# A change to a kernel

A Trainium2 kernel in raw Bass. Each change is traced through the code before it is run; then its result is given, and at the end why.

## The inputs

From the reference program:

~~~python
kernel_name = 'mk_pixart_seq_d1_seqx_r2_338e10'
~~~

The reference program's inputs, by name, type and shape:

~~~text
x: float32 [1, 4096, 512]
ctx_1024: float32 [1, 3202, 512]
cond_1024: float32 [1, 512]
L0_xcond_Wq: float32 [512, 512]
L0_xcond_bq: float32 [512]
L0_xcond_Wkv: float32 [512, 1024]
L0_xcond_bkv: float32 [1024]
L0_xcond_Wp: float32 [512, 512]
L0_xcond_bp: float32 [512]
L0_xcond_Wss_q: float32 [512, 1024]
L0_xcond_bss_q: float32 [1024]
L0_xcond_Wss_kv: float32 [512, 1024]
L0_xcond_bss_kv: float32 [1024]
~~~

## The kernel

This version passes the check below. Parts that the changes do not touch are left out, as marked.

~~~python
from contextlib import ExitStack
import concourse.bass as bass
from concourse import mybir
P = 128
F32 = mybir.dt.float32
I32 = mybir.dt.int32
ALU = mybir.AluOpType
ACT = mybir.ActivationFunctionType
AX_X = mybir.AxisListType.X
AX_XY = mybir.AxisListType.XY
RMAX = bass.bass_isa.ReduceOp.max
ds = bass.ds
# ... lines 13 to 16 left out
def cross_attention(nc, x, ctx, cond, Wq, bq, Wkv, bkv, Wp, bp, Wss_q, bss_q, Wss_kv, bss_kv, out):
    _, LQ, H = x.shape
    LKV = ctx.shape[1]
    DH = H // NH
    FT = H // P
    HG = P // DH
    NG = NH // HG
    QB = 512
    HB = QB // 2
    NB = LQ // QB
    TPB = QB // P
# ... lines 28 to 31 left out
    KB = -(-LKV // QB)
# ... lines 33 to 40 left out
    x2, ctx2, out2 = x[0], ctx[0], out[0]
# ... lines 42 to 46 left out
    h_dram = nc.dram_tensor("x_normal", [LQ, H], F32).ap()
    r_dram = nc.dram_tensor("l_recip", [NH, LQ], F32).ap()
# ... lines 49 to 59 left out
    def rows_of(h):
        return slice(h * DH, (h + 1) * DH)
    def halves_of(half):
        return slice(half * HB, (half + 1) * HB)
    def attention():
        with ExitStack() as st:
            def sb(name, shape, dt=F32):
                return st.enter_context(nc.sbuf_tensor(name, shape, dt))
            def sem(name):
                return st.enter_context(nc.semaphore(name))
            W = FT * QB
            wq = sb("wq", [P, FT, H])
            wp = sb("wp", [P, NG, H])
            qs = sb("qs", [P, NG, QB])
            xt = sb("xt", [P, FT, QB])
            xin = sb("xin", [P, TPB, H])
            ks = sb("ks", [P, NT * P])
            vg = sb("vg", [P, NT, P])
            kt = sb("kt", [P, NG, DH])
# ... lines 79 to 84 stand in the diff
            bss_b = sb("bss_b", [P, 2, HB])
            ss_row = sb("ss_row", [P, 2, HB])
            o_mid = bss_b[:, :, :].rearrange("p a b -> p (a b)")
            ident = sb("ident", [P, P])
# ... lines 89 to 96 left out
            silu_w = sb("silu_w", [P, FT, DH])
            stats = sb("stats", [P, TPB, 6])
            aggr = sb("aggr", [P, TPB, 2])
            var_eps = sb("var_eps", [P, TPB])
            rstd = sb("rstd", [P, TPB])
# ... lines 102 to 117 left out
            o_all = sb("o_all", [P, NG, QB])
            arena = sb("arena", [P, 14 * W])
            def part(i):
                return arena[:, i * W:(i + 1) * W]
            pt = [part(i).rearrange("p (h q) -> p h q", h=HG) for i in range(PR)]
            acc = [part(5 + i).rearrange("p (h q) -> p h q", h=HG) for i in range(2)]
            odd = [part(i).rearrange("p (h q) -> p h q", h=HG) for i in (7, 12)]
# ... lines 125 to 131 stand in the diff
            wss_q = arena[:, 4 * W:6 * W].rearrange("p (t n) -> p t n", t=FT)
            ct = [part(6 + i).rearrange("p (t q) -> p t q", t=FT) for i in range(2)]
            xs = [part(2 + i).rearrange("p (j f) -> p j f", j=TPB) for i in range(4)]
# ... lines 135 to 140 stand in the diff
            cond_in = sem("cond_in")
            bss_in = [sem(f"bss_in{i}") for i in range(2)]
# ... lines 143 to 147 left out
            wq_in = sem("wq_in")
# ... lines 149 to 151 left out
            x_in = sem("x_in")
            stat_step = sem("stat_step")
            rstd_ready = sem("rstd_ready")
            h_ready = sem("h_ready")
            t_ready = sem("t_ready")
            xt_ready = sem("xt_ready")
            kq_done = sem("kq_done")
            kq_taken = sem("kq_taken")
            v_done = sem("v_done")
            v_taken = sem("v_taken")
# ... lines 162 to 175 left out
            job_done = sem("job_done")
            job_taken = sem("job_taken")
# ... lines 178 to 185 left out
            r_in = sem("r_in")
# ... lines 187 to 196 stand in the diff
            part_done = sem("part_done")
            range_step = sem("range_step")
            flag_sum = sem("flag_sum")
# ... lines 200 to 224 stand in the diff
                    for g in range(NG):
                        u = NG * b + g
                        if g == 0:
# ... lines 228 to 239 stand in the diff
                            if b > 0:
# ... lines 241 to 249 left out
            JOBS = schedule()
# ... lines 251 to 254 left out
            def side_bank(u):
                return 7 - u % 2
# ... lines 257 to 585 left out
            with nc.Block() as block:
                @block.sync
                def _(sp):
                    def load_ctx(c):
                        if c >= 2:
                            sp.wait_ge(t_ready, FT * (seq_of(c - 2) + 1))
                        full = 1 if c == KB - 1 else TPB
                        sp.dma_start(cin[c % 2][:, 0:full, :], ctx2[c * QB:c * QB + full * P, :]
# ... lines 594 to 609 stand in the diff
                        if use > 0:
                            sp.wait_ge(xs_out[i], 16 * use)
                        sp.dma_start(xs[i], x2[b * QB:(b + 1) * QB, :].rearrange("(j p) f -> p j f", p=P)
                                     ).then_inc(xs_in[i], 16)
                    def store_stage(b):
                        i, use = stage(b)
                        sp.wait_ge(xs_ready[i], use + 1)
                        sp.dma_start(h_dram[b * QB:(b + 1) * QB, :].rearrange("(j p) f -> p j f", p=P), xs[i]
                                     ).then_inc(xs_out[i], 16)
                    def store_k(c):
                        n = QB if c < KB - 1 else LT
                        sp.wait_ge(kq_taken, kq_before(seq_of(c)) + FT)
                        sp.dma_start(k_dram[:, c * QB:c * QB + n].rearrange("(t p) q -> p t q", p=P),
# ... lines 623 to 629 stand in the diff
# ... lines 630 to 641 left out
                    def stored(c):
                        for par in range(2):
                            n = (c + 2 - par) // 2
                            sp.wait_ge(k_out[par], 16 * n)
                            sp.wait_ge(v_out[par], 16 * (n + (HG if c == KB - 1 and par == c % 2 else 0)))
                    def store_q(b, m):
# ... lines 648 to 654 stand in the diff
                        sp.wait_ge(job_taken, JOB["l", u] + 1)
                        sp.dma_start(l_dram[g * HG:(g + 1) * HG, b * QB:(b + 1) * QB],
                                     l_sb[0:P:DH, :]).then_inc(l_out, 16)
# ... lines 658 to 690 left out
                    def load_r(b, heads):
# ... lines 692 to 695 left out
                        for h in range(HG):
                            src = r_dram[0:heads, b * QB:(b + 1) * QB].rearrange("(g j) q -> j g q", j=HG)[h:h + 1, :, :]
# ... lines 698 to 710 stand in the diff
# ... lines 711 to 715 left out
                    for half in range(2):
                        sp.dma_start(wkv[:, :, half * H:(half + 1) * H],
                                     Wkv[:, half * H:(half + 1) * H].rearrange("(t p) n -> p t n", p=P)
# ... lines 719 to 735 stand in the diff
                        store_q(0, m)
                    for c in range(2, KB):
                        if c + 2 < KB:
                            load_ctx(c + 2)
# ... lines 740 to 768 stand in the diff
                    for b in range(NB):
                        for g in range(NG):
                            u = NG * b + g
# ... lines 772 to 779 stand in the diff
# ... lines 780 to 797 left out
# ... lines 798 to 809 stand in the diff
# ... lines 810 to 851 left out
                def _(pe):
                    def modulation_rows(w, n):
# ... lines 854 to 864 stand in the diff
                        for i in range(2):
# ... lines 866 to 874 stand in the diff
                                pe.wait_ge(xt_ready, FT * (s - 1) + f + 1)
# ... lines 876 to 879 left out
                    def keys_or_queries(s, m):
# ... lines 881 to 885 left out
                        if m == 0:
# ... lines 887 to 893 stand in the diff
                            if m == 0:
                                pe.wait_ge(xt_ready, FT * s + k + 1)
                            mm = nc.tensor.matmul(bank[:, 4 + 2 * (n % 2), 0:width], w[:, k, m * P:(m + 1) * P],
                                                  src[:, k, 0:width], start=(k == 0), stop=(k == FT - 1))
# ... lines 898 to 904 stand in the diff
# ... lines 905 to 931 left out
                    for s in range(N_SEQ):
                        kind, c = SEQ[s]
                        for i in range(FT):
# ... lines 935 to 937 left out
                            if kind == "c" and (c < KB - 1 or i == 0):
# ... lines 939 to 944 stand in the diff
# ... lines 945 to 949 left out
                    def scores(u, t):
                        g = u % NG
                        n = items(u) + 2 * t
                        if u == 0 and t == 0:
                            pe.wait_ge(xt_ready, FT * N_SEQ)
                            pe.wait_ge(kq_taken, KQ_JOBS)
# ... lines 956 to 962 stand in the diff
# ... lines 963 to 982 left out
                    def free(job):
                        if JOB[job] > 0:
                            pe.wait_ge(job_taken, JOB[job])
                        else:
# ... lines 987 to 998 stand in the diff
                    def denominators(u, of, half):
# ... lines 1000 to 1002 left out
                        for h in range(HG):
                            mm = nc.tensor.matmul(bank[rows_of(h), side_bank(u), halves_of(half)], ones[:, :],
                                                  acc[of % 2][:, h, halves_of(half)], start=True, stop=True,
# ... lines 1006 to 1021 stand in the diff
# ... lines 1022 to 1042 left out
                    def first_side(u, b, t):
                        if b > 0:
# ... lines 1045 to 1050 left out
                            if 16 <= t < 20:
# ... lines 1052 to 1060 stand in the diff
                            if 1 <= t < 5:
# ... lines 1062 to 1119 left out
                def _(act):
                    act.wait_ge(cond_in, 16)
# ... lines 1122 to 1133 stand in the diff
                    def modulate(s):
                        kind, c = SEQ[s]
# ... lines 1136 to 1148 stand in the diff
                        width = LT if kind == "c" and c == KB - 1 else QB
                        act.wait_ge(kq_done, n + 1)
# ... lines 1151 to 1161 left out
                    for s in range(N_SEQ):
                        for i in range(FT):
# ... lines 1164 to 1169 stand in the diff
                            act.wait_ge(consts, 6)
# ... lines 1171 to 1179 left out
                    def weights(u, t):
                        b, g = divmod(u, NG)
                        act.wait_ge(s_ready, items(u) + 2 * t + 1)
                        if NT * u + t - PR >= 0:
# ... lines 1184 to 1186 left out
                            else:
# ... lines 1188 to 1194 stand in the diff
                            if pair == 1:
                                act.wait_ge(s_ready, n + 1)
                            nc.scalar.activation(pt[t % PR][:, 2 * pair:2 * pair + 2, :], bank[:, first:first + 2, :],
                                                 ACT.Exp, scale=SCALE, bias=shift[:, g:g + 1]).then_inc(e_done, 1)
                    def finished(job):
                        act.wait_ge(job_done, DONE[job] + 1)
# ... lines 1201 to 1207 stand in the diff
                        if of > 0:
                            act.wait_ge(l_out, 16 * of)
                        nc.scalar.activation(l_sb[:, :], bank[:, side_bank(u), :], ACT.Copy).then_inc(job_taken, 1)
                    def take_tail(u, b):
                        finished(("p", b))
                        if b > 0:
# ... lines 1214 to 1224 stand in the diff
                            act.wait_ge(y_out[j], 16 * b)
# ... lines 1226 to 1234 left out
                    for u in range(UNITS):
                        b, g = divmod(u, NG)
                        for t in range(NT):
# ... lines 1238 to 1240 left out
                            if g == 0:
                                if b > 0 and t == 5:
                                    take_queries(u, b, 3, 0)
                                if b > 0 and t == 7:
# ... lines 1245 to 1256 stand in the diff
                                    take_output(u, b - 1, 0, 1)
# ... lines 1258 to 1276 left out
                def _(dve):
# ... lines 1278 to 1292 left out
                    def deviation(tiles, n):
# ... lines 1294 to 1296 left out
                        for j in tiles:
                            i = nc.vector.bn_aggr(aggr[:, j, :], stats[:, j, :])
# ... lines 1299 to 1306 stand in the diff
                        src = xin if kind == "x" else cin[c % 2]
# ... lines 1308 to 1313 left out
                        statistics(src, tiles, n)
# ... lines 1315 to 1339 stand in the diff
                    def modulation(w, n):
                        dve.wait_ge(v_done, n + 1)
# ... lines 1342 to 1353 stand in the diff
                        if c == KB - 1:
# ... lines 1355 to 1375 left out
                    take_values(1)
# ... lines 1377 to 1397 stand in the diff
                        if b > 0:
# ... lines 1399 to 1419 left out
                    def divide(b, groups):
                        dve.wait_ge(r_in, 16 * HG * (b + 1))
                        dve.wait_ge(tail_added, TAIL * (NG * b + groups))
                        if b > 0:
                            dve.wait_ge(job_done, DONE[y_last(b - 1, TPB - 1)] + 1)
                        for k in range(groups):
# ... lines 1426 to 1451 stand in the diff
                        if b > 0 and g == 1 and t == 17:
                            add_residual(b - 1, 1)
                        if b == NB - 1 and g == NG - 1:
                            if t == 10:
# ... lines 1456 to 1462 stand in the diff
# ... lines 1463 to 1511 left out
# ... lines 1512 to 1518 stand in the diff
# ... lines 1519 to 1523 left out
def kernel(**inputs):
# ... lines 1525 to 1530 left out
    for name in _INS:
        a = _np.ascontiguousarray(inputs[name])
        arrays[f"in_{name}_dram"] = a
        args.append(nc.dram_tensor(f"in_{name}_dram", a.shape, _mybir.dt.from_np(a.dtype), kind="ExternalInput").ap())
    shape = tuple(inputs['x'].shape)
    args.append(nc.dram_tensor("out_dram", shape, _mybir.dt.float32, kind="ExternalOutput").ap())
# ... lines 1537 to 1539 left out
~~~

## The check

Each version is built for the chip and then run in the instruction-level simulator with its race detector on. The run must end, and the outputs must be finite and agree with the reference within bounds. A version can fail by a data race, a semaphore race, a deadlock, NaN or inf, wrong values, a read of memory that it has not written, or a refusal by the build. The simulator fills memory that was never written with NaN and refuses most reads of bytes that still belong to an earlier tile.

## Change 1, to the kernel above

~~~diff
--- before.py
+++ after.py
@@ -79,6 +79,7 @@
             vt = sb("vt", [P, NG, TAIL])
             mod = sb("mod", [P, 2, 2 * FT])
             bq_c = sb("bq_c", [P, FT])
+            bq_in = sb("bq_in", [P, FT])
             bk_c = sb("bk_c", [P, FT])
             bv_b = sb("bv_b", [P, H])
             bp_b = sb("bp_b", [P, H])
@@ -125,7 +126,7 @@
             acc2 = odd[0]
             on = part(8).rearrange("p (g q) -> p g q", g=NG)
             r_b = part(9).rearrange("p (g q) -> p g q", g=NG)
-            xy = part(10).rearrange("p (j f) -> p j f", j=TPB)
+            xy = [part(i).rearrange("p (j f) -> p j f", j=TPB) for i in (10, 13)]
             y_sb = part(11).rearrange("p (j f) -> p j f", j=TPB)
             wkv = arena[:, 0:2 * W].rearrange("p (t n) -> p t n", t=FT)
             wss_kv = arena[:, 2 * W:4 * W].rearrange("p (t n) -> p t n", t=FT)
@@ -135,6 +136,8 @@
             cin = [part(8 + i).rearrange("p (j f) -> p j f", j=TPB) for i in range(2)]
             k_st = [part(10 + i).rearrange("p (t q) -> p t q", t=FT) for i in range(2)]
             v_st = [part(12 + i).rearrange("p (j f) -> p j f", j=TPB) for i in range(2)]
+            x_quarters = xin[:, :, :].rearrange("p j f -> p (j f)").rearrange("p (k t f) -> p k t f", t=FT, f=DH)
+            x_turned = xt[:, :, :].rearrange("p t (k q) -> p k t q", q=DH)
             bank = st.enter_context(nc.psum_tensor("bank", [P, 8, 512], F32))
             consts = sem("consts")
             fills = sem("fills")
@@ -187,10 +190,10 @@
             on_ready = sem("on_ready")
             xy_in = sem("xy_in")
             xy_ready = sem("xy_ready")
-            xl_in = sem("xl_in")
             y_added = sem("y_added")
             y_out = [sem(f"y_out{j}") for j in range(TPB)]
-            x_ready = sem("x_ready")
+            turned = sem("turned")
+            wq_scaled = sem("wq_scaled")
             xs_in = [sem(f"xs_in{i}") for i in range(4)]
             xs_ready = [sem(f"xs_ready{i}") for i in range(4)]
             xs_out = [sem(f"xs_out{i}") for i in range(4)]
@@ -200,25 +203,37 @@
             SEQ = [("c", 0), ("c", 1), ("x", 0)] + [("c", c) for c in range(2, KB)]
             N_SEQ = len(SEQ)
             SAMPLE_AFTER = 2
-            NORMS = [("s", 0), ("s", 1), ("s", 2), ("s", 3), ("s", 4), ("x", 2), ("s", 5), ("x", 3), ("s", 6), ("x", 4), ("x", 5),
-                     ("s", 7), ("x", 6), ("x", 7), ("x", 1)]
+            NORMS = [("s", 0), ("s", 1), ("s", 2), ("s", 3), ("s", 4), ("x", 1), ("s", 5), ("x", 2), ("s", 6), ("x", 3), ("x", 4),
+                     ("s", 7), ("x", 5), ("x", 6), ("x", 7)]
             NORM = {item: n for n, item in enumerate(NORMS)}
+            def mod_cols(row, c):
+                half = row[:, c // 2 * H:(c // 2 + 1) * H].rearrange("p (r t f) -> p t r f", r=HG, t=FT)
+                return half[:, 2 * (c % 2):2 * (c % 2) + 2, :, :]
             def stage(b):
-                return (b - 2) % 4, (b - 2) // 4
+                return (b - 1) % 4, (b - 1) // 4
             def seq_of(c):
                 return c if c < 2 else c + 1
             def kq_before(s):
                 return FT * s
             def v_before(s):
                 kind, c = SEQ[s]
-                done = 2 + (2 if s >= 1 else 0)
+                done = 2 + (2 if s >= 1 else 0) + (1 if s >= 2 else 0)
                 for k, n in SEQ[:s]:
                     if k == "c":
                         done += TPB
                 return done
             KQ_JOBS = FT * N_SEQ
-            V_JOBS = 2 + 2 + TPB * (KB - 1) + 2
+            V_JOBS = 2 + 2 + 1 + TPB * (KB - 1) + 2
+            BIAS_JOB = v_before(1) + 2
+            def v_job(s, j):
+                return v_before(s) + j + (1 if s == 1 and j >= 2 else 0)
             OUT_CUTS = (0, 176, 344, QB)
+            def q_parts(m):
+                return 3 if m == NG - 1 else 2
+            def q_cols(m, i):
+                return slice(OUT_CUTS[i], OUT_CUTS[i + 1]) if m == NG - 1 else halves_of(i)
+            def q_last(b, m):
+                return "q", b, m, q_parts(m) - 1
             def schedule():
                 jobs = []
                 for b in range(NB):
@@ -228,12 +243,8 @@
                             if b > 0:
                                 jobs.append(("q", b, 3, 0))
                                 jobs.append(("l", u - 1))
-                                jobs.append(("q", b, 3, 1))
-                            if b + 1 < NB:
-                                jobs.append(("x", b + 1, 0))
+                                jobs.extend(("q", b, 3, i) for i in range(1, q_parts(3)))
                             jobs.append(("p", b))
-                            if b + 1 < NB:
-                                jobs.extend(("x", b + 1, f) for f in range(1, FT))
                             if b > 0:
                                 jobs.extend(("y", b - 1, 0, i) for i in range(2))
                         else:
@@ -594,16 +605,17 @@
                                      .rearrange("(j p) f -> p j f", p=P)).then_inc(c_in[c % 2], 16)
                         if c == KB - 1:
                             sp.dma_start(cin[c % 2][0:TAIL, 1, :], ctx2[NT * P:LKV, :]).then_inc(c_in[c % 2], 16)
-                    def load_x(b):
+                    def load_quarters(b):
+                        i, use = stage(b)
                         if b == 1:
-                            sp.wait_ge(t_ready, FT * (2 + 1))
-                        elif b >= 2:
-                            i, use = stage(b)
-                            sp.wait_ge(job_done, DONE["x", b - 1, FT - 1] + 1)
-                            sp.wait_ge(xs_out[i], 16 * (use + 1))
-                        src = x2 if b < 2 else h_dram
-                        sp.dma_start(xin[:, :, :], src[b * QB:(b + 1) * QB, :].rearrange("(j p) f -> p j f", p=P)
-                                     ).then_inc(x_in, 16)
+                            sp.wait_ge(h_ready, 3)
+                        else:
+                            sp.wait_ge(turned, b - 1)
+                        sp.wait_ge(xs_out[i], 16 * (use + 1))
+                        for r in range(HG):
+                            src = h_dram[b * QB:(b + 1) * QB, r * P:(r + 1) * P]
+                            sp.dma_start(xin[rows_of(r), :, :].rearrange("p j f -> p (j f)").rearrange("p (k f) -> p k f", f=P),
+                                         src.rearrange("(k p) f -> p k f", p=DH)).then_inc(x_in, 16)
                     def load_stage(b):
                         i, use = stage(b)
                         sp.wait_ge(v_done, 1 if i < 2 else v_before(1) - 1)
@@ -623,7 +635,7 @@
                                      k_st[c % 2][:, :, 0:n]).then_inc(k_out[c % 2], 16)
                     def store_v(c):
                         full = TPB if c < KB - 1 else 1
-                        sp.wait_ge(v_taken, v_before(seq_of(c)) + (TPB if c < KB - 1 else 2))
+                        sp.wait_ge(v_taken, v_job(seq_of(c), full - 1) + (1 if c < KB - 1 else 2))
                         sp.dma_start(v_dram[c * QB:c * QB + full * P, :].rearrange("(j p) f -> p j f", p=P),
                                      v_st[c % 2][:, 0:full, :]).then_inc(v_out[c % 2], 16)
                         if c == KB - 1:
@@ -648,7 +660,7 @@
                         if b == 0:
                             sp.wait_ge(kq_taken, kq_before(2) + m + 1)
                         else:
-                            sp.wait_ge(job_taken, JOB["q", b, m, 1] + 1)
+                            sp.wait_ge(job_taken, JOB[q_last(b, m)] + 1)
                         sp.dma_start(q_dram[m * P:(m + 1) * P, b * QB:(b + 1) * QB], qs[:, m, :]).then_inc(q_out[m], 16)
                     def store_l(u):
                         b, g = divmod(u, NG)
@@ -698,13 +710,10 @@
                             sp.dma_start(r_b[rows_of(h), 0:groups, :],
                                          src.broadcast_to([DH, groups, QB])).then_inc(r_in, 16)
                     def load_xy(b):
-                        if b == NB - 1:
-                            sp.wait_ge(job_done, DONE["x", b, FT - 1] + 1)
-                        elif b > 0:
-                            sp.wait_ge(y_added, TPB * b)
-                        dst = xin if b == NB - 1 else xy
-                        sp.dma_start(dst[:, :, :], x2[b * QB:(b + 1) * QB, :].rearrange("(j p) f -> p j f", p=P)
-                                     ).then_inc(xl_in if b == NB - 1 else xy_in, 16)
+                        if b > 1:
+                            sp.wait_ge(y_added, TPB * (b - 1))
+                        sp.dma_start(xy[b % 2][:, :, :], x2[b * QB:(b + 1) * QB, :].rearrange("(j p) f -> p j f", p=P)
+                                     ).then_inc(xy_in, 16)
                     def store_y(b, j):
                         sp.wait_ge(y_added, TPB * b + j + 1)
                         sp.dma_start(out2[b * QB + j * P:b * QB + (j + 1) * P, :], y_sb[:, j, :]).then_inc(y_out[j], 16)
@@ -719,17 +728,18 @@
                                      ).then_inc(wkv_in[half], 16)
                     load_ctx(1)
                     sp.dma_start(wss_q, Wss_q.rearrange("(t p) n -> p t n", p=P)).then_inc(wss_in[0], 16)
-                    load_x(0)
-                    sp.dma_start(wq[:, :, :], Wq.rearrange("(t p) n -> p t n", p=P)).then_inc(wq_in, 16)
+                    sp.dma_start(xin[:, :, :], x2[0:QB, :].rearrange("(j p) f -> p j f", p=P)).then_inc(x_in, 16)
+                    for r in range(HG):
+                        sp.dma_start(wq[rows_of(r), :, :], Wq[r * P:(r + 1) * P, :].rearrange("(t p) n -> p t n", p=DH)
+                                     ).then_inc(wq_in, 16)
                     load_ctx(2)
                     sp.dma_start(wp[:, :, :], Wp.rearrange("(g p) n -> p g n", p=P)).then_inc(wp_in, 16)
                     sp.dma_start(bp_b[:, :], bp.rearrange("(a n) -> a n", a=1).broadcast_to([P, H])).then_inc(bp_in, 16)
                     load_ctx(3)
                     store_k(0)
                     store_v(0)
-                    load_x(1)
+                    load_stage(1)
                     load_stage(2)
-                    load_stage(3)
                     store_k(1)
                     store_v(1)
                     for m in range(NG):
@@ -740,29 +750,32 @@
                         store_k(c)
                         store_v(c)
                         if c == 2:
-                            store_stage(2)
+                            store_stage(1)
+                            load_stage(3)
                             load_stage(4)
-                            load_stage(5)
                             stored(1)
                             load_kv(0, 0)
                         if c == 3:
-                            store_stage(3)
-                            load_stage(6)
+                            store_stage(2)
+                            load_stage(5)
                             stored(2)
                             load_kv(0, 1)
+                            load_stage(6)
+                        if c == 4:
+                            store_stage(3)
+                            store_stage(4)
                             load_stage(7)
-                        if c == 4:
-                            store_stage(4)
-                            store_stage(5)
                             stored(3)
                             load_kv(0, 2)
                         if c == 5:
+                            store_stage(5)
                             store_stage(6)
-                            store_stage(7)
                             stored(4)
                             load_kv(0, 3)
+                    store_stage(7)
                     stored(KB - 1)
                     load_kv(0, 4)
+                    load_quarters(1)
                     for k in range(TAIL):
                         sp.dma_start(vt[:, :, k], v_dram[NT * P + k, :].rearrange("(g p) -> p g", p=P),
                                      allow_slow_non_contiguous=True).then_inc(vt_in, 16)
@@ -772,8 +785,6 @@
                             more = u + 1 < UNITS
                             if u > 0:
                                 load_kv(u, NC - 1)
-                            if g == 0 and b > 0:
-                                load_xy(b - 1)
                             if more:
                                 load_kv(u + 1, 0)
                             if g == 1 and b > 0:
@@ -798,12 +809,12 @@
                             if more:
                                 load_kv(u + 1, 2)
                             load_tail(u)
-                            if g == 0 and b + 2 < NB:
-                                load_x(b + 2)
+                            if g == 1:
+                                load_xy(b)
+                            if g == 1 and b + 2 < NB:
+                                load_quarters(b + 2)
                             if g > 0 and b > 0:
                                 store_y(b - 1, g)
-                            if g == 0 and b == NB - 1:
-                                load_xy(b)
                             if more:
                                 load_kv(u + 1, 3)
                             if g > 0 and b + 1 < NB:
@@ -854,11 +865,14 @@
                         pe.wait_ge(wss_in[w], 16)
                         if n > 1:
                             pe.wait_ge(v_taken, n - 1)
-                        src = wss_kv if w == 1 else wss_q
                         for k in range(FT):
                             for c in range(HG):
-                                mm = nc.tensor.matmul(bank[rows_of(c), 5 + 2 * (n % 2), 0:HB], silu_w[:, k, :],
-                                                      src[:, k, c * HB:(c + 1) * HB], start=(k == 0), stop=(k == FT - 1))
+                                out = bank[rows_of(c), 5 + 2 * (n % 2), 0:HB]
+                                src = wss_kv[:, k, c * HB:(c + 1) * HB]
+                                if w == 0:
+                                    out = out.rearrange("p (t r f) -> p t r f", t=2, r=HG)
+                                    src = mod_cols(wss_q[:, k, :], c)
+                                mm = nc.tensor.matmul(out, silu_w[:, k, :], src, start=(k == 0), stop=(k == FT - 1))
                         mm.then_inc(v_done, 1)
                     def modulation_columns(w, n):
                         pe.wait_ge(v_taken, n)
@@ -866,9 +880,17 @@
                             mm = nc.tensor.matmul(bank[:, 5 + 2 * (n % 2), i:2 * FT:2], ss_row[:, w, i * P:(i + 1) * P],
                                                   ident[:, 0:P:DH], start=True, stop=True)
                         mm.then_inc(v_done, 1)
+                    def query_bias():
+                        pe.wait_ge(wq_in, 16 * HG)
+                        pe.wait_ge(v_taken, BIAS_JOB - 1)
+                        for m in range(NG):
+                            for k in range(FT):
+                                mm = nc.tensor.matmul(bank[:, 5 + 2 * (BIAS_JOB % 2), m:m + 1], wq[:, k, m * P:(m + 1) * P],
+                                                      mod[:, 0, FT + k:FT + k + 1], start=(k == 0), stop=(k == FT - 1))
+                        mm.then_inc(v_done, 1)
                     def transposes(s):
                         kind, c = SEQ[s]
-                        src = xin if kind == "x" else cin[c % 2]
+                        src = o_all if kind == "x" else cin[c % 2]
                         pe.wait_ge(h_ready, s + 1)
                         for f in range(FT):
                             if s > 0:
@@ -887,7 +909,7 @@
                             if s == 0:
                                 pe.wait_ge(wkv_in[0], 16)
                             if kind == "x":
-                                pe.wait_ge(wq_in, 16)
+                                pe.wait_ge(wq_scaled, 1)
                         if n >= 2:
                             pe.wait_ge(kq_taken, n - 1)
                         for k in range(FT):
@@ -898,7 +920,7 @@
                         mm.then_inc(kq_done, 1)
                     def values(s, j):
                         c = SEQ[s][1]
-                        n = v_before(s) + j
+                        n = v_job(s, j)
                         if s == 0 and j == 0:
                             pe.wait_ge(wkv_in[1], 16)
                         pe.wait_ge(v_taken, n - 1)
@@ -939,6 +961,8 @@
                                 values(s, i)
                             if kind == "c" and c == KB - 1 and i == 1:
                                 value_tail(s)
+                            if s == 1 and i == 1:
+                                query_bias()
                             if i == 1 and s + 1 < N_SEQ:
                                 if s == SAMPLE_AFTER + 1:
                                     pe.wait_ge(sample_max, NG)
@@ -956,7 +980,7 @@
                         if u == 0 and t == 1:
                             pe.wait_ge(v_taken, V_JOBS)
                         if t == 0 and u >= NG:
-                            pe.wait_ge(job_taken, JOB["q", u // NG, g, 1] + 1)
+                            pe.wait_ge(job_taken, JOB[q_last(u // NG, g)] + 1)
                         if t % CT == 0:
                             pe.wait_ge(k_in[t // CT], 32 * (u + 1))
                         for pair in range(2):
@@ -987,12 +1011,15 @@
                             pe.wait_ge(v_taken, V_JOBS)
                     def project_queries(u, b, m, half, k):
                         job = ("q", b, m, half)
+                        cols = q_cols(m, half)
                         if k == 0:
                             free(job)
+                        if k == 0 and m == 0 and half == 0:
+                            pe.wait_ge(turned, b)
                         for c in range(HG):
                             col = m * P + c * DH
-                            mm = nc.tensor.matmul(bank[rows_of(c), side_bank(u), halves_of(half)], wq[:, k, col:col + DH],
-                                                  xt[:, k, halves_of(half)], start=(k == 0), stop=(k == FT - 1),
+                            mm = nc.tensor.matmul(bank[rows_of(c), side_bank(u), cols], wq[:, k, col:col + DH],
+                                                  xt[:, k, cols], start=(k == 0), stop=(k == FT - 1),
                                                   skip_group_check=True)
                         if k == FT - 1:
                             mm.then_inc(job_done, 1)
@@ -1006,16 +1033,6 @@
                                                   skip_group_check=True)
                         if half == 1:
                             mm.then_inc(job_done, 1)
-                    def turn_queries(u, b, f):
-                        free(("x", b, f))
-                        if f == 0 and b == 1:
-                            pe.wait_ge(x_ready, 1)
-                        if f == 0 and b > 1:
-                            pe.wait_ge(x_in, 16 * (b + 1))
-                        for j in range(TPB):
-                            mm = nc.tensor.transpose(bank[:, side_bank(u), j * P:(j + 1) * P],
-                                                     xin[:, j, f * P:(f + 1) * P], ident[:, :])
-                        mm.then_inc(job_done, 1)
                     def tail_scores(u, b):
                         free(("p", b))
                         if b == 0:
@@ -1052,9 +1069,9 @@
                                 output(u, b - 1, 0, 0, t - 16)
                             if 20 <= t < 24:
                                 output(u, b - 1, 0, 1, t - 20)
-                        if b + 1 < NB and t in (11, 13, 14, 15):
-                            turn_queries(u, b + 1, max(t - 12, 0))
-                        if t == 12:
+                        if b > 0 and 11 <= t < 15:
+                            project_queries(u, b, 3, 2, t - 11)
+                        if t == 15:
                             tail_scores(u, b)
                     def later_side(u, b, g, t):
                         if b > 0:
@@ -1122,12 +1139,18 @@
                     nc.scalar.activation(silu_e[:, :], cond_c[:, :], ACT.Exp, scale=-1.0).then_inc(silu_step, 1)
                     for w, bias in ((1, bss_kv), (0, bss_q)):
                         for c in range(HG):
-                            act.dma_start(bss_b[rows_of(c), w, :],
-                                          bias[c * HB:(c + 1) * HB].rearrange("(a n) -> a n", a=1)
-                                          .broadcast_to([DH, HB])).then_inc(bss_in[w], 16)
+                            row = bias.rearrange("(a n) -> a n", a=1)
+                            if w == 1:
+                                act.dma_start(bss_b[rows_of(c), w, :], row[:, c * HB:(c + 1) * HB].broadcast_to([DH, HB])
+                                              ).then_inc(bss_in[w], 16)
+                            else:
+                                for t in range(2):
+                                    act.dma_start(bss_b[rows_of(c), w, t * P:(t + 1) * P].rearrange("p (r f) -> p r f", r=HG),
+                                                  mod_cols(row, c)[:, t, :, :].broadcast_to([DH, HG, DH])
+                                                  ).then_inc(bss_in[w], 16)
                     act.dma_start(bk_c[:, :], bkv[0:H].rearrange("(t p) -> p t", p=P),
                                   allow_slow_non_contiguous=True).then_inc(bias_in, 16)
-                    act.dma_start(bq_c[:, :], bq.rearrange("(t p) -> p t", p=P),
+                    act.dma_start(bq_in[:, :], bq.rearrange("(t p) -> p t", p=P),
                                   allow_slow_non_contiguous=True).then_inc(bias_in, 16)
                     act.dma_start(bv_b[:, :], bkv[H:2 * H].rearrange("(a n) -> a n", a=1)
                                   .broadcast_to([P, H])).then_inc(bias_in, 16)
@@ -1136,13 +1159,21 @@
                         w = 1 if kind == "c" else 0
                         dst = xt if kind == "x" else ct[c % 2]
                         width = QB if c < KB - 1 else 2 * P
-                        if s == 0 or kind == "x":
-                            act.wait_ge(v_taken, 2 if w == 1 else v_before(1))
+                        if s == 0:
+                            act.wait_ge(v_taken, 2)
                         for f in range(FT):
                             act.wait_ge(t_ready, FT * s + f + 1)
+                            if kind == "x":
+                                nc.scalar.activation(dst[:, f, :], bank[:, f, :], ACT.Copy).then_inc(xt_ready, 1)
+                                continue
                             nc.scalar.activation(dst[:, f, 0:width], bank[:, f, 0:width], ACT.Identity,
                                                  scale=mod[:, w, f:f + 1],
                                                  bias=mod[:, w, FT + f:FT + f + 1]).then_inc(xt_ready, 1)
+                    def scale_queries():
+                        act.wait_ge(v_done, BIAS_JOB + 1)
+                        for k in range(FT):
+                            i = nc.scalar.activation(wq[:, k, :], wq[:, k, :], ACT.Copy, scale=mod[:, 0, k:k + 1])
+                        i.then_inc(wq_scaled, 1)
                     def take_keys_or_queries(s, m):
                         kind, c = SEQ[s]
                         n = kq_before(s) + m
@@ -1164,6 +1195,8 @@
                             take_keys_or_queries(s, i)
                             if i == 1 and s + 1 < N_SEQ:
                                 modulate(s + 1)
+                            if s == 1 and i == 2:
+                                scale_queries()
                         if s == 5:
                             act.wait_ge(group_max, 1)
                             nc.scalar.activation(shift[:, :], g_max[:, :], ACT.Copy, scale=-SCALE).then_inc(shift_ready, 1)
@@ -1188,7 +1221,7 @@
                                 act.wait_ge(p_added, added(u) + add_of(t - PR))
                         if u == 0 and t == 2:
                             for i in range(3):
-                                act.wait_ge(xs_out[i], 32 if i < 2 else 16)
+                                act.wait_ge(xs_out[i], 32)
                         for pair in range(2):
                             n = items(u) + 2 * t + pair
                             first = 2 * (n % RING)
@@ -1201,7 +1234,7 @@
                     def take_queries(u, b, m, half):
                         finished(("q", b, m, half))
                         act.wait_ge(q_out[m], 16 * b)
-                        nc.scalar.activation(qs[:, m, halves_of(half)], bank[:, side_bank(u), halves_of(half)],
+                        nc.scalar.activation(qs[:, m, q_cols(m, half)], bank[:, side_bank(u), q_cols(m, half)],
                                              ACT.Identity, bias=bq_c[:, m:m + 1]).then_inc(job_taken, 1)
                     def take_denominators(u, of):
                         finished(("l", of))
@@ -1214,11 +1247,6 @@
                             act.wait_ge(pt_out, 16 * NG * b)
                         nc.scalar.activation(p_tail[:, :], bank[:, side_bank(u), :], ACT.Exp, scale=SCALE,
                                              bias=shift_t[:, :]).then_inc(job_taken, 1)
-                    def modulate_queries(u, b, f):
-                        finished(("x", b, f))
-                        nc.scalar.activation(xt[:, f, :], bank[:, side_bank(u), :], ACT.Identity,
-                                             scale=mod[:, 0, f:f + 1], bias=mod[:, 0, FT + f:FT + f + 1]
-                                             ).then_inc(job_taken, 1)
                     def take_output(u, b, j, i):
                         finished(("y", b, j, i))
                         if b > 0:
@@ -1245,12 +1273,10 @@
                                     take_denominators(u, u - 1)
                                 if b > 0 and t == 11:
                                     take_queries(u, b, 3, 1)
-                                if b + 1 < NB and t == 12:
-                                    modulate_queries(u, b + 1, 0)
-                                if t == 13:
+                                if b > 0 and t == 15:
+                                    take_queries(u, b, 3, 2)
+                                if t == 16:
                                     take_tail(u, b)
-                                if b + 1 < NB and 14 <= t < 17:
-                                    modulate_queries(u, b + 1, t - 13)
                                 if b > 0 and t == 20:
                                     take_output(u, b - 1, 0, 0)
                                 if b > 0 and t == 24:
@@ -1299,8 +1325,12 @@
                         i.then_inc(stat_step, 1)
                         dve.wait_ge(stat_step, 3 * n + 2)
                         nc.vector.tensor_scalar_add(var_eps[:, :], aggr[:, :, 1], EPS).then_inc(stat_step, 1)
-                    def normalise(src, j):
-                        return nc.vector.tensor_scalar(src[:, j, :], src[:, j, :], aggr[:, j, 0:1], rstd[:, j:j + 1],
+                    def normalise(src, j, dst):
+                        to, rows = dst[:, j, :], src[:, j, :]
+                        if dst is o_all:
+                            to = to.rearrange("p (t r f) -> p r t f", t=FT, r=HG)
+                            rows = rows.rearrange("p (r t f) -> p r t f", t=FT, r=HG)
+                        return nc.vector.tensor_scalar(to, rows, aggr[:, j, 0:1], rstd[:, j:j + 1],
                                                        ALU.subtract, ALU.mult)
                     def prepare(s):
                         kind, c = SEQ[s]
@@ -1315,25 +1345,21 @@
                         deviation(tiles, n)
                         dve.wait_ge(rstd_ready, n + 1)
                         for j in tiles:
-                            i = normalise(src, j)
+                            i = normalise(src, j, o_all if kind == "x" else src)
                         i.then_inc(h_ready, 1)
                     def prepare_rows(b):
                         n = NORM["x", b]
-                        if b == 1:
-                            dve.wait_ge(x_in, 32)
-                            src, ready = xin, x_ready
-                        else:
-                            i, use = stage(b)
-                            dve.wait_ge(xs_in[i], 16 * (use + 1))
-                            src, ready = xs[i], xs_ready[i]
+                        i, use = stage(b)
+                        dve.wait_ge(xs_in[i], 16 * (use + 1))
+                        src, ready = xs[i], xs_ready[i]
                         statistics(src, range(TPB), n)
                         deviation(range(TPB), n)
                         dve.wait_ge(rstd_ready, n + 1)
                         for j in range(TPB):
-                            i = normalise(src, j)
+                            i = normalise(src, j, src)
                         i.then_inc(ready, 1)
                     def modulation_row(w, n):
-                        dve.wait_ge(bss_in[w], 16 * HG)
+                        dve.wait_ge(bss_in[w], 16 * HG * (2 - w))
                         dve.wait_ge(v_done, n + 1)
                         nc.vector.tensor_tensor(ss_row[:, w, :], bank[:, 5 + 2 * (n % 2), 0:HB], bss_b[:, w, :], ALU.add
                                                 ).then_inc(v_taken, 1)
@@ -1342,12 +1368,18 @@
                         src = bank[:, 5 + 2 * (n % 2), 0:2 * FT]
                         nc.vector.tensor_scalar_add(mod[:, w, 0:FT], src[:, 0:FT], 1.0)
                         nc.vector.tensor_copy(mod[:, w, FT:2 * FT], src[:, FT:2 * FT]).then_inc(v_taken, 1)
+                    def query_bias():
+                        dve.wait_ge(v_done, BIAS_JOB + 1)
+                        nc.vector.tensor_tensor(bq_c[:, :], bank[:, 5 + 2 * (BIAS_JOB % 2), 0:NG], bq_in[:, :], ALU.add
+                                                ).then_inc(v_taken, 1)
                     def take_values(s):
                         c = SEQ[s][1]
                         if c >= 2:
                             dve.wait_ge(v_out[c % 2], 16 * (c // 2))
                         for j in range(TPB if c < KB - 1 else 1):
-                            n = v_before(s) + j
+                            n = v_job(s, j)
+                            if n == BIAS_JOB + 1:
+                                query_bias()
                             dve.wait_ge(v_done, n + 1)
                             nc.vector.tensor_tensor(v_st[c % 2][:, j, :], bank[:, 5 + 2 * (n % 2), :], bv_b[:, :],
                                                     ALU.add).then_inc(v_taken, 1)
@@ -1377,21 +1409,21 @@
                     prepare(3)
                     prepare(4)
                     sample_maxima()
-                    prepare_rows(2)
+                    prepare_rows(1)
                     for s in range(3, N_SEQ):
                         take_values(s)
                         if s + 2 < N_SEQ:
                             prepare(s + 2)
                         if s == 3:
+                            prepare_rows(2)
+                        if s == 4:
                             prepare_rows(3)
-                        if s == 4:
                             prepare_rows(4)
+                        if s == 5:
                             prepare_rows(5)
-                        if s == 5:
                             prepare_rows(6)
+                        if s == 6:
                             prepare_rows(7)
-                        if s == 6:
-                            prepare_rows(1)
                     def invert(b, heads):
                         rows = slice(0, heads * P // NH)
                         dve.wait_ge(l_in, 16 * (1 + TAIL) * (b + 1))
@@ -1426,26 +1458,30 @@
                             nc.vector.tensor_tensor(on[:, k, :], o_all[:, k, :], r_b[:, k, :], ALU.mult
                                                     ).then_inc(on_ready, 1)
                     def add_bias(b):
-                        if b == NB - 1:
-                            dve.wait_ge(xl_in, 16)
-                        else:
-                            dve.wait_ge(xy_in, 16 * (b + 1))
+                        dve.wait_ge(xy_in, 16 * (b + 1))
                         dve.wait_ge(bp_in, 16)
-                        rows = xin if b == NB - 1 else xy
+                        rows = xy[b % 2]
                         nc.vector.tensor_tensor(rows[:, :, :], rows[:, :, :], bp_b[:, :].unsqueeze(1).broadcast_to([P, TPB, H]),
                                                 ALU.add).then_inc(xy_ready, 1)
                     def add_residual(b, j):
                         dve.wait_ge(job_taken, JOB[y_last(b, j)] + 1)
                         dve.wait_ge(xy_ready, b + 1)
-                        nc.vector.tensor_tensor(y_sb[:, j, :], y_sb[:, j, :], xy[:, j, :], ALU.add).then_inc(y_added, 1)
+                        nc.vector.tensor_tensor(y_sb[:, j, :], y_sb[:, j, :], xy[b % 2][:, j, :], ALU.add).then_inc(y_added, 1)
+                    def turn_queries(b):
+                        dve.wait_ge(x_in, 16 + 16 * HG * b)
+                        if b == 1:
+                            dve.wait_ge(kq_done, kq_before(3))
+                        else:
+                            dve.wait_ge(job_done, DONE[q_last(b - 1, NG - 1)] + 1)
+                        nc.vector.transpose(x_turned, x_quarters).then_inc(turned, 1)
                     def first_side(b, t):
+                        if b + 1 < NB and t == 18:
+                            turn_queries(b + 1)
                         if b > 0:
                             if t == 10:
                                 invert(b - 1, NH)
                             if t == 14:
                                 divide(b - 1, NG)
-                            if t == 20:
-                                add_bias(b - 1)
                     def later_side(b, g, t):
                         if b > 0 and t == (3 if g == 1 else 17):
                             add_residual(b - 1, 0 if g == 1 else g)
@@ -1456,7 +1492,7 @@
                                 invert(b, NH - HG)
                             if t == 15:
                                 divide(b, NG - 1)
-                        if b == NB - 1 and g == 2 and t == 10:
+                        if g == 2 and t == 10:
                             add_bias(b)
                     for u in range(UNITS):
                         b, g = divmod(u, NG)
@@ -1512,7 +1548,7 @@
                     nc.vector.tensor_tensor(l_ok[:, 2:3], l_ok[:, 0:1], l_ok[:, 1:2], ALU.mult).then_inc(range_step, 1)
                     for j in range(TPB):
                         dve.wait_ge(part_done, j + 1)
-                        nc.vector.tensor_tensor(y_sb[:, j, :], bank[:, j, :], xin[:, j, :], ALU.add).then_inc(y_added, 1)
+                        nc.vector.tensor_tensor(y_sb[:, j, :], bank[:, j, :], xy[(NB - 1) % 2][:, j, :], ALU.add).then_inc(y_added, 1)
                     dve.wait_ge(flag_sum, 1)
                     nc.vector.tensor_scalar(flag[:, :], bank[0:1, 7, 0:1], P - 0.5, None, ALU.is_lt).then_inc(flag_ready, 1)
                     with again(dve):
~~~

### Trace

1. Hunks in order.
- Buffers: `bq_in` [P, FT] is added. `xy` becomes parts 10 and 13. Views `x_quarters` (xin) and `x_turned` (xt) appear.
- Semaphores: `xl_in` and `x_ready` go; `turned` and `wq_scaled` come.
- `NORMS`, `stage`, `v_before` and `V_JOBS` change; `mod_cols`, `BIAS_JOB`, `v_job`, `q_parts`, `q_cols` and `q_last` are new. The "x" jobs leave the schedule.
- SP: `load_quarters`, reordered stages, permuted `wq` load, new `load_xy` placement.
- PE: permuted modulation row, `query_bias`, transposes from `o_all`, third part of q(b,3), tail at t=15.
- ACT: permuted bias DMAs, plain copy to `xt`, `scale_queries`, shifted takes.
- DVE: `normalise` with a destination, `query_bias`, stage reorder, `turn_queries`, `xy[b % 2]`.

2. Sizes. `NORMS` has s=0..7 and x=1..7, so N_SEQ=8, KB=7, NB=8. `mod_cols` with HG=4 and DH=32 implies FT=4 and H=512. One part is W=2048 floats. The only new SBUF is `bq_in`, 16 bytes of data per partition; the total cannot be formed.

3. Does the feature permutation agree everywhere? `wq[rows_of(r)]` takes rows r*128+t*32+p, so partition 32r+p, tile t holds feature 128r+32t+p. `mod_cols` puts feature 128r+32t+f at position 128t+32r+f. Chunk c gives scale or shift by c//2 and tiles 2(c%2), +1. `modulation_columns` writes column 2c+i from chunk c, half i: c=1 gives scale tiles 2, 3; c=2 gives shift tiles 0, 1. `normalise` into `o_all` uses the same order, so the PE transpose lands it on partition 32r+f. All four agree.

4. Bias DMAs: for w=0 there are 4*2 of them, 128 in all. `16 * HG * (2 - w)` gives 128, and 64 for w=1. The shapes [32,4,32] match.

5. V job numbers. Values(0) are 2..5; 6 and 7 fit the query modulation; `v_before(1)`=8. Values(1) are 8, 9, then 11, 12; `BIAS_JOB`=10; `v_before(2)`=13. `V_JOBS`=31, and `v_before(7)`=29 plus 2 agrees. `store_v` waits 13 for c=1 and 31 for c=6. PE order is values(1,1), `query_bias`, transposes(2), values(1,2). DVE order calls `query_bias` when n==11. The orders match.

6. Bias job hazards. Job 10 uses bank 5, last used by job 8; `pe.wait_ge(v_taken, BIAS_JOB - 1)` is 9, so job 8 is taken. It also covers job 7, which wrote `mod`. Four groups share bank 5, each finished before the next start; by the PSUM page of the Trainium skill a first matmul clears bits and not data, so earlier columns survive. `wq_in` reaches 64 from four DMAs issued before `load_ctx(2)`.

7. Does `scale_queries` overwrite `wq` while PE reads it? `act.wait_ge(v_done, BIAS_JOB + 1)` is 11, after the last bias matmul. PE reads `wq` again only past `pe.wait_ge(wq_scaled, 1)`. The bias thus uses raw weights and q uses scaled ones: Wq^T(shift)+bq plus (scale*Wq)^T h. The math holds. In place elementwise, a per-partition scale: ACTIVATE takes such a pointer operand.

8. `bq_c` is now written by DVE and read by ACT at s=2 with no direct wait on v_taken. PE's values(1,3) is n=12 and waits v_taken>=11, which is exactly the bias taken. The s=2 queries follow on PE, and ACT waits their `kq_done`. Ordered. The write of `bq_in` counts on `bias_in`; its wait lies in left-out lines, with the number of DMAs unchanged.

9. Can the prologue deadlock? PE's transposes(2) wait h_ready 3. If `prepare(2)` followed `take_values(1)`, jobs 11 and 12 would already have blocked the earlier version, so it precedes. ACT takes keys(1,2), then scales; PE has issued job 10 well before. No cycle.

10. Stages: b=1..7 map to i=0,1,2,3,0,1,2. SP at c=2 stores 1, loads 3 and 4; at c=3 stores 2, loads 5 and 6; at c=4 stores 3 and 4, loads 7. DVE does rows 1 before s=3, 2 after, 3 and 4 at s=4, 5 and 6 at s=5, 7 at s=6. Rows 5 and 6 need SP through c=3, which needs only `take_values(4)`. Rows 7 needs SP at c=4, after `take_values(5)`. `prepare(7)` needs `load_ctx(6)`, issued at the head of c=4. All advance. The s/x pattern of `NORMS` is unchanged, matching any rstd loop by position. xs[0..2] are each stored twice, as `xs_out[i], 32` states; xs[3], part 5, once as before.

11. `load_quarters(1)` overwrites `xin`. Its readers are now only DVE; h_ready 3 closes them. `xs_out[0]`>=16 closes the DRAM write of x_normal. For b=5 it waits 32, the second store. Later loads wait `turned` b-1. x_in is 16+64b, and each load starts only after the former was awaited, so no increments mix.

12. Turning: xin[32r+p, k*128+t*32+f] = h[32k+p, 128r+32t+f]. A 32x32 block transpose, which the VectorE page states is done independently per block, gives xt[32r+f, t, 32k+q]. That is the layout of step 3. Input and output are both [P,16,4,32], in SBUF, separate. The Trainium skill does not say whether a four-dimensional pattern or fp32 is accepted.

13. xt hazards. `turn_queries(1)` waits kq_done 12, the last s=2 query. `turn_queries(2)` waits job q(1,3,2), which PE does at t=11..14 of unit 4; DVE turns at t=18 there. The last is turn(7) in b=6. PE's q(b,0,0) waits turned>=b. Closed both ways.

14. Side jobs for b>0: q30, l, q31, q32, p, y. PE starts q32 at t=11 while ACT takes q31 at t=11; p at 15 with q32 taken at 15; y at 16 with p taken at 16. The same zero lag existed for the x jobs. Columns 0:176, 176:344, 344:512 tile QB. If SP held r loads behind p, DVE at t=14 would wait on ACT t=16, which needs adds only to t=11; no cycle. `store_q` and `scores` use `q_last`.

15. `xy`: part 10 was k_st[0], part 13 v_st[1]; `stored(KB - 1)` precedes both loads. No listed arena view uses 13 afterwards. `load_xy(b)` waits y_added 4(b-1), all of block b-2, the last user of that half. `add_bias(b)` at g=2 follows the load at g=1 and precedes every residual. Could xy_in mix two loads? SP reaches block b+1 only behind score progress, which depends on DVE past that bias. The final add reads xy[1], loaded for b=7.

16. `o_all` before the loop: its other setup users, if any, are left out. Attention writes it only after s=2 is finished.

17. Weighing: no fault stands. The riskiest new access is the turn into `xt`, closed by `dve.wait_ge(job_done, DONE[q_last(b - 1, NG - 1)] + 1)`. Residual risk sits in the operand rules for the transpose and in left-out lines using `xin` or `o_all`. The forecast is that the version passes.

Verdict before the run: it passes the check (chance of passing: 80 in 100).

### Result

The version passed the check. It also gave the right result on a Trainium2 chip.

## Why change 1 passed

A near version failed with a data race:

~~~text
RaceCondition: Single-core race (core 0)
WRITE(arena) without proper synchronization with prior op READ(arena) that updates v_out1 to 16, but this WRITE only waited on v_out1 >= 0. The prior op is SDMA packets on HWDGE queue of SP (qSPDynamicHW) engines 0,1,2,3,4,5,6,7,8,9,10,11,12,13,14,15 (#24 on engine 0).
Prior Instruction I-84 :  SP DMACopy wait:S[v_taken]>=12 out=[dt.float32@v_full_set+262144:[[512, 128], [65536, 4], [1, 512]]] in=[dt.float32@arena_set+26624:[[28672, 128], [512, 4], [1, 512]]] queue=qSPDynamicHW mode=Copy oob_is_err=True cce_op=AluOpType.bypass single_packet=False ant_dge_precooked=True  update:S[v_out1]+=16
[cut]
~~~

From that version to this one:

~~~diff
--- before.py
+++ after.py
@@ -636,5 +636,5 @@
                     def store_v(c):
                         full = TPB if c < KB - 1 else 1
-                        sp.wait_ge(v_taken, v_before(seq_of(c)) + (TPB if c < KB - 1 else 2))
+                        sp.wait_ge(v_taken, v_job(seq_of(c), full - 1) + (1 if c < KB - 1 else 2))
                         sp.dma_start(v_dram[c * QB:c * QB + full * P, :].rearrange("(j p) f -> p j f", p=P),
                                      v_st[c % 2][:, 0:full, :]).then_inc(v_out[c % 2], 16)
~~~

The place that could most easily break is the store of `v_st[1]`. The inserted bias job is `BIAS_JOB` = 8 + 2 = 10, and it falls inside the values of `("c", 1)`. Those four values are therefore jobs 8, 9, 11 and 12. The last one is in the buffer only when `v_taken` reaches 13. The line `sp.wait_ge(v_taken, v_job(seq_of(c), full - 1) + (1 if c < KB - 1 else 2))` gives 12 + 1 = 13.

The near version kept `v_before(seq_of(c)) + (TPB if c < KB - 1 else 2)`, which is 8 + 4 = 12. That count is met once job 11 is taken, so the row block j=3 may still be unwritten when the DMA reads it. The message shows this: I-84 waits `S[v_taken]>=12` and reads `arena_set+26624`, which is 13 × 2048, part 13, `v_st[1]`. The racing WRITE is not named; it is likely DVE's `take_values(1)` at j=3, whose `v_out` wait applies only for c >= 2, matching `v_out1 >= 0`.

The rule comes from the code: a threshold on a shared counter must count every increment up to and including that of the last needed write. Other chunks hold the bias job wholly before or after their values, so both formulas agree there; for c=6 both give 31.

The trace in hindsight. The forecast was right. Step 5 decided it: it recounted jobs 8, 9, 11, 12 and the wait of 13 for c=1, though it did not say that 12 would release the store one job early. The last step ranked the turn into `xt` as riskiest instead.

Step 9 is false in "jobs 11 and 12 would already have blocked the earlier version": there `v_before(1)` was also 8 and no bias job existed, so those values were jobs 10 and 11. Its order of `prepare(2)` is an inference from left-out lines. Steps 8 (`bias_in` wait) and 16 (`o_all` users) rest on left-out lines too. The result settles step 12's doubt: this fp32 transpose on four-dimensional patterns builds and gives right values, on the chip as well.

To carry over. When a job is inserted in the middle of a run counted by a shared semaphore, recompute every wait that was written as start plus length, including the DMA stores that read the buffers, and check that each counts the last needed job under its new number.
